# A change to a kernel

A Trainium2 kernel in Tile for eight cores. Each change is traced through the code before it is run; then its result is given, and at the end why.

## The inputs

From the reference program:

~~~python
kernel_name = 'mk_macaron_d1_jaxref_r8_19b785'
_drawn_inputs = setup_float32
def setup_float32(seed: int=0):
    np.random.seed(seed)
    _w = jnp.asarray
    def _L0_attn_setup():
        import jax, jax.numpy as jnp
        from jax import lax
        import numpy as np
        D_MODEL, D_INNER, D_STATE, D_CONV, DT_RANK = (128, 256, 16, 4, 64)
        B, L = (2, 128)
        key = jax.random.key(0)
        ks = jax.random.split(key, 10)
        s = lambda *sh: 1.0 / np.sqrt(sh[0])
        return {'x': jax.random.normal(ks[0], (B, L, D_MODEL), jnp.float32), 'W_in': jax.random.normal(ks[1], (D_MODEL, 2 * D_INNER), jnp.float32) * s(D_MODEL), 'conv_w': jax.random.normal(ks[2], (D_INNER, D_CONV), jnp.float32) * s(D_CONV), 'conv_b': jax.random.normal(ks[3], (D_INNER,), jnp.float32) * 0.1, 'W_x': jax.random.normal(ks[4], (D_INNER, DT_RANK + 2 * D_STATE), jnp.float32) * s(D_INNER), 'W_dt': jax.random.normal(ks[5], (DT_RANK, D_INNER), jnp.float32) * s(DT_RANK), 'b_dt': jax.random.uniform(ks[6], (D_INNER,), jnp.float32, -4.0, -2.0), 'A_log': jnp.log(jnp.broadcast_to(jnp.arange(1, D_STATE + 1, dtype=jnp.float32), (D_INNER, D_STATE))), 'D_param': jnp.ones((D_INNER,), jnp.float32), 'W_out': jax.random.normal(ks[7], (D_INNER, D_MODEL), jnp.float32) * s(D_INNER)}
    _L0_attn_in = _L0_attn_setup()
    def _L0_ffn_setup():
        import jax, jax.numpy as jnp
        import numpy as np
        B, S, H = (2, 128, 128)
        E, F = (8, 512)
        GATE_TEMP = 0.1
        key = jax.random.key(0)
        ks = jax.random.split(key, 6)
        s_h = 1.0 / np.sqrt(H)
        s_f = 1.0 / np.sqrt(F)
        return {'hidden_states': jax.random.normal(ks[0], (B, S, H), dtype=jnp.float32), 'w_router': jax.random.normal(ks[1], (H, E), dtype=jnp.float32) * s_h, 'w_gating': jax.random.normal(ks[2], (H, E), dtype=jnp.float32) * s_h, 'w_gate': jax.random.normal(ks[3], (E, H, F), dtype=jnp.float32) * s_h, 'w_up': jax.random.normal(ks[4], (E, H, F), dtype=jnp.float32) * s_h, 'w_down': jax.random.normal(ks[5], (E, F, H), dtype=jnp.float32) * s_f}
    _L0_ffn_in = _L0_ffn_setup()
    _d = {'L0_attn_x': _L0_attn_in['x'], 'L0_attn_W_in': _L0_attn_in['W_in'], 'L0_attn_conv_w': _L0_attn_in['conv_w'], 'L0_attn_conv_b': _L0_attn_in['conv_b'], 'L0_attn_W_x': _L0_attn_in['W_x'], 'L0_attn_W_dt': _L0_attn_in['W_dt'], 'L0_attn_b_dt': _L0_attn_in['b_dt'], 'L0_attn_A_log': _L0_attn_in['A_log'], 'L0_attn_D_param': _L0_attn_in['D_param'], 'L0_attn_W_out': _L0_attn_in['W_out'], 'L0_ffn_w_router': _L0_ffn_in['w_router'], 'L0_ffn_w_gating': _L0_ffn_in['w_gating'], 'L0_ffn_w_gate': _L0_ffn_in['w_gate'], 'L0_ffn_w_up': _L0_ffn_in['w_up'], 'L0_ffn_w_down': _L0_ffn_in['w_down']}
    _x0 = _d['L0_attn_x']
    _d['L0_attn_x'] = jax.random.normal(jax.random.fold_in(jax.random.key(0), 1), (4, 1024, 128), dtype=_x0.dtype)
    del _x0
    return _d
def setup_float32(seed=0):
    import zlib
    import numpy as np
    out = dict(_drawn_inputs(seed))
    spreads = {'L0_attn_D_param': (1.0, 0.2)}
    factors = {}
    for name, (base, spread) in spreads.items():
        noise = np.random.default_rng([zlib.crc32(name.encode()), seed]).standard_normal(out[name].shape)
        drawn = base * np.exp(spread * noise) if base else spread * noise
        out[name] = jnp.asarray(drawn.astype(out[name].dtype))
    for name, factor in factors.items():
        out[name] = (out[name] * factor).astype(out[name].dtype)
    return out
def setup_inputs():
    return {k: jnp.asarray(v).astype(jnp.bfloat16) for k, v in setup_float32(0).items()}
~~~

## The kernel

This version passes the check below.

~~~python
import functools
import math
import concourse.bass as bass
import concourse.tile as tile
from concourse import mybir
from concourse.libnrt import (
    TRN2_NUM_CORES_PER_NODE,
    PhysicalAddress,
    get_dma_mask_from_physical,
    logical_to_physical_core_id,
)
BF = mybir.dt.bfloat16
F32 = mybir.dt.float32
AF = mybir.ActivationFunctionType
OP = mybir.AluOpType
AX = mybir.AxisListType
ET = mybir.EngineType
NODE = TRN2_NUM_CORES_PER_NODE
NE, H, F, DI, NS = 8, 128, 512, 256, 16
NCH = 2
TC = 512
TO = 256
BOTH = ("core_a", "core_b")
def input_shard_spec():
    return {
        "L0_attn_x": (BOTH, None, None),
        "L0_attn_W_dt": (None, "hbm"),
        "L0_attn_b_dt": ("hbm",),
        "L0_attn_A_log": ("hbm", None),
        "L0_attn_D_param": ("hbm",),
    }
@functools.cache
def _phys(base, r, node_id_4):
    return logical_to_physical_core_id(base + r, node_id_4, trn_type="TRN2")
def _route(arm, to_rank, skip=0, count=16):
    base = arm.logical - arm.logical % 8
    dst = _phys(base, to_rank, arm.node_id_4)
    full = get_dma_mask_from_physical(int(arm) % NODE, dst)
    eng = [e for e in range(16) if full >> e & 1 and not skip >> e & 1][:count]
    assert len(eng) == count, (eng, count)
    mask = sum(1 << e for e in eng)
    return PhysicalAddress.from_phys(dst), mask
def _transfer(arm, to_rank, src, dst, sem, skip=0, count=8):
    pa, mask = _route(arm, to_rank, skip, count)
    return bass.RemoteDMATransfer(
        dma_engine_mask=mask,
        srcs=[src],
        dsts=[bass.Dst(dst, rid=pa.rid, pnc=pa.pnc, write_sem=sem.sem)],
        alu_op=bass.HOSTGEN_ALU_COPY,
    ), mask
def kernel(tc: tile.TileContext, ins: dict, outs: list) -> None:
    nc = tc.nc
    out = outs[0]
    I = {k.replace("L0_attn_", "").replace("L0_ffn_", ""): v for k, v in ins.items()}
    from contextlib import ExitStack
    with ExitStack() as es:
        P1 = es.enter_context(tc.sbuf_pool(name="const", bufs=1))
        silu_load = P1.tile([128, 3], F32, name="silu_load")
        W2 = es.enter_context(tc.sbuf_pool(name="work", bufs=2))
        W3 = es.enter_context(tc.sbuf_pool(name="work3", bufs=3))
        WA = es.enter_context(tc.sbuf_pool(name="decay", bufs=6))
        W4 = es.enter_context(tc.sbuf_pool(name="work4", bufs=4))
        WD = es.enter_context(tc.sbuf_pool(name="diags", bufs=7))
        PS = es.enter_context(tc.psum_pool(name="ps", bufs=2))
        PS1 = es.enter_context(tc.psum_pool(name="ps1", bufs=1))
        XN = [P1.tile([128, 16 + TC], BF, name=f"XN{c}") for c in range(NCH)]
        Y = [P1.tile([128, 2, TO], BF, name=f"Y{c}") for c in range(NCH)]
        G = [P1.tile([128, 8, 2 * H], BF, name=f"G{c}") for c in range(NCH)]
        for c in range(NCH):
            nc.gpsimd.memset(XN[c][:, 0:16], 0.0)
            nc.vector.memset(G[c][:].rearrange("p r f -> p (r f)").bitcast(F32), 0.0)
        cc = es.enter_context(
            tc.collective(
                replica_groups=[list(range(8))],
                shared_outs=[*(t[:] for t in XN), *(t[:] for t in Y), *(t[:] for t in G)],
                sems=3 * NCH,
            )
        )
        sem_x, sem_y, sem_g = cc.sems[0:NCH], cc.sems[NCH:2 * NCH], cc.sems[2 * NCH:3 * NCH]
        es.enter_context(tc.manual_schedule(engines={ET.Activation, ET.Pool, ET.PE}))
        pid = nc.sync.partition_id()
        hb = nc.sync.snap(pid % 2)
        xin = P1.tile([128, NCH, 2 * H], BF, name="xin")
        xv = I["x"][:, :, :].rearrange("b (c h p j) d -> (b h) p c (j d)", c=NCH, h=2, p=128, j=2)
        nc.sync.dma_start(out=xin[:], in_=xv[bass.ds(hb, 1), :, :, :].rearrange("h p c f -> p (h c) f"))
        wr = P1.tile([128, 2, NE], BF, name="wr")
        nc.scalar.dma_start(out=wr[:, 0, :], in_=I["w_router"][:, :])
        nc.scalar.dma_start(out=wr[:, 1, :], in_=I["w_gating"][:, :])
        wg = P1.tile([128, NE, F], BF, name="wg")
        wu = P1.tile([128, NE, F], BF, name="wu")
        wd = P1.tile([128, NE, 4, H], BF, name="wd")
        for e0, e1 in ((0, 1), (1, 2), (2, 4), (4, 8)):
            nc.sync.dma_start(out=wg[:, e0:e1, :], in_=I["w_gate"][e0:e1, :, :].rearrange("e h f -> h e f"))
            nc.sync.dma_start(out=wu[:, e0:e1, :], in_=I["w_up"][e0:e1, :, :].rearrange("e h f -> h e f"))
            nc.scalar.dma_start(
                out=wd[:, e0:e1].rearrange("p e c h -> p e (c h)"),
                in_=I["w_down"][e0:e1, :, :].rearrange("e (p c) h -> p e (c h)", c=4),
            )
        ohb = nc.sync.snap(1 - hb)
        win = P1.tile([128, 3, 128], BF, name="win")
        wiv = I["W_in"][:, :].rearrange("h (q d) -> q h d", d=128)
        cwv = I["conv_w"][:, :].rearrange("(q d) k -> q (d k)", q=2)
        cwb = P1.tile([128, 2, 128, 4], BF, name="cwb")
        cb = P1.tile([1, 2, 128], BF, name="cb")
        cbc = P1.tile([128, 2], BF, name="cbc")
        cbv = I["conv_b"][:].rearrange("(q d) -> q d", q=2)
        wx = P1.tile([128, 2, 96], BF, name="wx")
        wxv = I["W_x"][:, :].rearrange("(q d) c -> q d c", q=2)
        for i, r in ((0, hb), (1, ohb)):
            nc.sync.dma_start(out=win[:, i, :], in_=wiv[bass.ds(r, 1), :, :].rearrange("q h d -> h (q d)"))
            nc.sync.dma_start(
                out=cwb[:, i].rearrange("p d k -> p (d k)"),
                in_=cwv[bass.ds(r, 1), :].rearrange("q f -> (q f)").partition_broadcast(128),
            )
            nc.sync.dma_start(out=cb[:, i, :], in_=cbv[bass.ds(r, 1), :])
            nc.sync.dma_start(out=cbc[:, i:i + 1], in_=cbv[bass.ds(r, 1), :].rearrange("q d -> d q"))
            nc.sync.dma_start(out=wx[:, i, :], in_=wxv[bass.ds(r, 1), :, :].rearrange("q d c -> d (q c)"))
        nc.sync.dma_start(
            out=win[:, 2, :], in_=wiv[bass.ds(nc.sync.snap(hb + 2), 1), :, :].rearrange("q h d -> h (q d)")
        )
        wdt = P1.tile([64, 128], BF, name="wdt")
        nc.sync.dma_start(out=wdt[:], in_=I["W_dt"][:, :])
        bdt = P1.tile([128, 1], BF, name="bdt")
        nc.sync.dma_start(out=bdt[:], in_=I["b_dt"][:].rearrange("(d o) -> d o", o=1))
        alog = P1.tile([128, NS], BF, name="alog")
        nc.sync.dma_start(out=alog[:], in_=I["A_log"][:, :])
        dpb = P1.tile([128, 1], BF, name="dpb")
        nc.sync.dma_start(out=dpb[:], in_=I["D_param"][:].rearrange("(d o) -> d o", o=1))
        wo = P1.tile([128, 2, H], BF, name="wo")
        nc.sync.dma_start(out=wo[:], in_=I["W_out"][:, :].rearrange("(s d) h -> d s h", s=2))
        mhalf = P1.tile([128, 4], F32, name="mhalf")
        nc.gpsimd.memset(mhalf[:], -0.5)
        ident = P1.tile([128, 128], BF, name="ident")
        nc.gpsimd.memset(ident[:], 1.0)
        nc.gpsimd.affine_select(
            out=ident[:], in_=ident[:], pattern=[[1, 128]], compare_op=OP.is_equal, fill=0.0,
            base=0, channel_multiplier=-1,
        )
        base = P1.tile([128, 2, 2, NE], F32, name="base")
        nc.gpsimd.memset(base[:, :, 0], math.e)
        nc.gpsimd.memset(base[:, :, 1], math.exp(10.0))
        ones = P1.tile([1, TC], BF, name="ones")
        nc.gpsimd.memset(ones[:], 1.0)
        def diag(out, in_, n):
            nc.gpsimd.affine_select(
                out=out, in_=in_.unsqueeze(2).to_broadcast([128, n, 128]),
                pattern=[[0, n], [1, 128]], compare_op=OP.is_equal, fill=0.0, base=0, channel_multiplier=-1,
            )
        nc.scalar.activation(silu_load[:, 0:1], mhalf[:, 0:1], AF.Exp)
        def busy(lhs, rhs, n, cols):
            for i in range(n):
                nc.tensor.matmul(warm[:, 0:cols], lhs, rhs, start=True, stop=True)
        warm = PS1.tile([128, TC], F32, name="warm", tag="py")
        busy(ident[:], ident[:].unsqueeze(1).to_broadcast([128, 2, 128]), 22, 256)
        K = {}
        def variance(X):
            st = W2.tile([128, 2, 6], F32, name="st")
            mv = W2.tile([128, 2, 2], F32, name="mv")
            for j in range(2):
                nc.vector.bn_stats(st[:, j], X[:, j])
                nc.vector.bn_aggr(mv[:, j], st[:, j])
            ve = W2.tile([128, 2], F32, name="ve")
            nc.vector.tensor_scalar(ve[:], mv[:, :, 1], 1e-5, None, op0=OP.add)
            return mv, ve
        def rstd(V):
            rs = W2.tile([128, 2], F32, name="rs")
            nc.gpsimd.tensor_tensor(rs[:], V[1][:], mhalf[:, 0:2], op=OP.pow)
            return V[0], rs
        def normalize(X, V):
            mv, rs = V
            xn = W3.tile([128, 2, H], BF, name="xn")
            for j in range(2):
                nc.vector.tensor_scalar(
                    xn[:, j], X[:, j], mv[:, j, 0:1], rs[:, j:j + 1], op0=OP.subtract, op1=OP.mult
                )
            return xn
        def chain(shape, dt, name):
            if K.get("free"):
                return PS1.tile(shape, dt, name=name, tag="py")
            return PS.tile(shape, dt, name=name, tag="m")
        def transposed(xn):
            pt = chain([128, 2, 128], BF, "pt")
            for j in range(2):
                nc.tensor.transpose(pt[:, j], xn[:, j], ident[:])
            return pt
        def flip(P):
            P["pt"] = transposed(P["xn"])
        def flipped(P):
            P["xT"] = W2.tile([128, 2, 128], BF, name="xT")
            nc.vector.tensor_copy(P["xT"][:], P["pt"][:])
        def logits(P):
            xT = P["xT"]
            pl = chain([128, 2, 2, NE], F32, "pl")
            for j in range(2):
                nc.tensor.matmul(pl[:, j], xT[:, j], wr[:], start=True, stop=True)
            P["pl"] = pl
        def exponents(P):
            pl = P["pl"]
            mx = W2.tile([128, 2, 2], F32, name="mx")
            nc.vector.tensor_reduce(mx[:], pl[:], axis=AX.X, op=OP.max)
            lg = W2.tile([128, 2, 2, NE], F32, name="lg")
            nc.vector.tensor_tensor(
                lg[:], pl[:], mx[:].unsqueeze(3).to_broadcast([128, 2, 2, NE]), op=OP.subtract
            )
            P["lg"] = lg
        def exps(P, on_pool=False):
            lg = P["lg"]
            P["ex"] = ex = W2.tile([128, 2, 2, NE], F32, name="ex")
            if on_pool:
                nc.gpsimd.tensor_tensor(ex[:], base[:], lg[:], op=OP.pow)
            else:
                nc.scalar.activation(ex[:, :, 0], lg[:, :, 0], AF.Exp)
                nc.scalar.activation(ex[:, :, 1], lg[:, :, 1], AF.Exp, scale=10.0)
        def weigh(P):
            ex = P["ex"]
            sm = W2.tile([128, 2, 2], F32, name="sm")
            nc.vector.tensor_reduce(sm[:], ex[:], axis=AX.X, op=OP.add)
            pp = W2.tile([128, 2, NE], F32, name="pp")
            nc.vector.tensor_tensor(pp[:], ex[:, :, 0], ex[:, :, 1], op=OP.mult)
            sp = W2.tile([128, 2], F32, name="sp")
            nc.vector.tensor_reduce(sp[:], pp[:], axis=AX.X, op=OP.add)
            ss = W2.tile([128, 2], F32, name="ss")
            nc.vector.tensor_tensor(ss[:], sm[:, :, 0], sm[:, :, 1], op=OP.mult)
            nc.vector.scalar_tensor_tensor(ss[:], ss[:], 1e-9, sp[:], op0=OP.mult, op1=OP.add)
            rc = W2.tile([128, 2], F32, name="rc")
            nc.vector.reciprocal(rc[:], ss[:])
            cw = W2.tile([128, NE, 2], F32, name="cw")
            nc.vector.scalar_tensor_tensor(
                cw[:].rearrange("p e j -> p j e"), pp[:], 0.5, rc[:].unsqueeze(2).to_broadcast([128, 2, NE]),
                op0=OP.mult, op1=OP.mult,
            )
            raw = P["R"]
            dc = W2.tile([128, NE - 2, 2, 128], BF, name="dc")
            for ep in range(raw // 2, NE // 2):
                diag(
                    dc[:, 2 * ep - raw:2 * ep + 2 - raw].rearrange("p e j t -> p (e j) t"),
                    cw[:, 2 * ep:2 * ep + 2].rearrange("p e j -> p (e j)"), 4,
                )
            P["xe"] = W2.tile([128, NE - 2, TO], BF, name="xe")
            P.update(dc=dc, cw=cw)
        def scale(P, ep):
            raw = P["R"]
            if raw > 2:
                pb = PS1.tile([128, 2, 2, 128], F32, name="pb", tag="py")
            else:
                pb = PS.tile([128, 2, 2, 128], F32, name="pb", tag="m")
            for k in range(2):
                for j in range(2):
                    nc.tensor.matmul(pb[:, k, j], P["xn"][:, j], P["dc"][:, 2 * ep + k - raw, j], start=True, stop=True)
            P["pb", ep] = pb
        def scaled(P, ep):
            raw = P["R"]
            nc.scalar.copy(
                P["xe"][:, 2 * ep - raw:2 * ep + 2 - raw, :], P["pb", ep][:].rearrange("p k j t -> p k (j t)")
            )
        def ffn(P, X, hooks):
            xf = P["xT"][:].rearrange("p j t -> p (j t)")
            P["X"] = X
            hidden = {}
            raw = P["R"]
            def down(i):
                e, cp = divmod(i, 2)
                if i == 0:
                    P["both"] = PS1.tile([128, 2, 2, H], F32, name="acc")
                    P["acc"] = P["both"][:, 0]
                    P["raw", 0] = P["both"][:, 1]
                if 1 <= e < min(raw, 3) and cp == 0:
                    P["raw", e] = PS.tile([128, 2, H], F32, name="raw", tag="m")[:]
                if e == 3:
                    P["raw", 3] = P["both"][:, 1]
                to, first, last = (P["raw", e], e, e) if e < raw else (P["acc"], raw, NE - 1)
                for k in range(2):
                    c = 2 * cp + k
                    for j in range(2):
                        nc.tensor.matmul(
                            to[:, j], hidden[i][:, k, j * 128:(j + 1) * 128], wd[:, e, c, :],
                            start=(e == first and c == 0 and j == 0), stop=(e == last and c == 3 and j == 1),
                        )
            for i in range(2 * NE):
                e, cp = divmod(i, 2)
                for f in hooks.get(i, ()):
                    f()
                g = PS.tile([128, 2, TO], F32, name="g")
                u = PS.tile([128, 2, TO], F32, name="u")
                for k in range(2):
                    wsl = slice(2 * cp + k, F, 4)
                    nc.tensor.matmul(g[:, k], wg[:, e, wsl], xf, start=True, stop=True)
                for k in range(2):
                    wsl = slice(2 * cp + k, F, 4)
                    nc.tensor.matmul(
                        u[:, k], wu[:, e, wsl], xf if e < raw else P["xe"][:, e - raw, :], start=True, stop=True
                    )
                sg = W4.tile([128, 2, TO], BF, name="sg")
                nc.scalar.activation(sg[:], g[:], AF.Silu)
                hh = W4.tile([128, 2, TO], BF, name="hh")
                nc.vector.tensor_tensor(hh[:], u[:], sg[:], op=OP.mult)
                hidden[i] = hh
                if i >= 2:
                    down(i - 2)
                yield
            for i in (2 * NE - 2, 2 * NE - 1):
                down(i)
                yield
        def fold(P, e):
            R = W2.tile([128, 2, H], F32, name="XR")
            for j in range(2):
                nc.vector.scalar_tensor_tensor(
                    R[:, j], P["raw", e][:, j], P["cw"][:, e, j:j + 1], P["X"][:, j], op0=OP.mult, op1=OP.add
                )
            P["X"] = R[:]
        def back(P, R):
            nc.vector.tensor_tensor(R[:], P["acc"], P["X"], op=OP.add)
        def send_x(c, xn2):
            pt = transposed(xn2)
            xs = W2.tile([128, TO], BF, name="xs")
            nc.vector.tensor_copy(xs[:].rearrange("h (p j) -> h j p", j=2), pt[:])
            for arm in tc.SwitchCoreId([ET.Pool]):
                r = arm.logical % 8
                at = 16 + (r % 2) * TO
                t1, m1 = _transfer(arm, r, xs[:], XN[c][:, at:at + TO], sem_x[c])
                t2, m2 = _transfer(arm, r ^ 1, xs[:], XN[c][:, at:at + TO], sem_x[c], skip=m1)
                cc.remote_dma_fused([t1, t2])
        def mamba_setup():
            Aneg = P1.tile([128, NS], F32, name="Aneg")
            af = P1.tile([128, NS], F32, name="af")
            nc.gpsimd.tensor_copy(af[:], alog[:])
            nc.gpsimd.tensor_tensor(Aneg[:], base[:, 0, 0, 0:1].to_broadcast([128, NS]), af[:], op=OP.pow)
            nc.gpsimd.tensor_scalar(Aneg[:], Aneg[:], -1.0, None, op0=OP.mult)
            cbf = P1.tile([128, 2], F32, name="cbf")
            nc.gpsimd.tensor_copy(cbf[:], cbc[:])
            bdtf = P1.tile([128, 1], F32, name="bdtf")
            nc.gpsimd.tensor_copy(bdtf[:], bdt[:])
            diagD = P1.tile([128, 128], BF, name="diagD")
            nc.gpsimd.tensor_tensor(diagD[:], ident[:], dpb[:, 0:1].to_broadcast([128, 128]), op=OP.mult)
            wh = P1.tile([128, 3, 128], BF, name="wh")
            nc.gpsimd.tensor_scalar(wh[:], win[:], 0.5, None, op0=OP.mult)
            cbh = P1.tile([1, 2, 128], BF, name="cbh")
            nc.gpsimd.tensor_scalar(cbh[:], cb[:], 0.5, None, op0=OP.mult)
            wk = P1.tile([128, 2, 4, 128], BF, name="wk")
            for i in range(2):
                for k in range(4):
                    nc.gpsimd.tensor_tensor(wk[:, i, k, :], wh[:, i, :], cwb[:, i, :, k], op=OP.mult)
            K.update(Aneg=Aneg, bdtf=bdtf, diagD=diagD, wh=wh, cbh=cbh, cbf=cbf, wk=wk)
        def dt_weights():
            pw = PS.tile([64, 2, 128], BF, name="pw", tag="m")
            for i in range(2):
                nc.tensor.transpose(pw[:, i], wx[:, i, 0:64], ident[:])
            K["wxT"] = P1.tile([64, 2, 128], BF, name="wxT")
            nc.vector.tensor_copy(K["wxT"][:], pw[:])
        def dt_weights2():
            wxT = K["wxT"]
            pv = PS.tile([128, 2, 128], F32, name="pv", tag="m")
            for i in range(2):
                nc.tensor.matmul(pv[:, i], wxT[:, i], wdt[:], start=True, stop=True)
            wc = P1.tile([128, 2, 128], BF, name="wc")
            nc.vector.tensor_copy(wc[:], pv[:])
            K.update(wc=wc)
        def silu2(out, p, by_tanh, bias=0.0):
            if by_tanh:
                th = W2.tile([128, TC], BF, name="th")
                nc.scalar.activation(th[:], p[:], AF.Tanh)
                nc.vector.scalar_tensor_tensor(out, th[:], 1.0, p[:], op0=OP.add, op1=OP.mult)
            else:
                nc.scalar.activation(out, p[:], AF.Silu, scale=2.0, bias=bias)
        def prefix(c, S):
            xc = P1.tile([128, 2, TC], BF, name=f"xc{c}")
            sz = P1.tile([128, TC], BF, name=f"sz{c}")
            bc = P1.tile([128, 32, 4], BF, name=f"bc{c}")
            S.update(xc=xc, sz=sz, bc=bc, dg={})
            T = {}
            def arrive():
                cc.wait_inc(sem_x[c], 16, acquire=[XN[c][:, 16:16 + TC]])
                if c + 1 < NCH:
                    nc.gpsimd.tensor_copy(XN[c + 1][:, 13:16], XN[c][:, 16 + TC - 3:16 + TC])
            def conv(i, k0, k1):
                if k0 == 0:
                    T[i] = PS.tile([128, TC], F32, name="pc", tag="m")
                    if c:
                        nc.tensor.matmul(T[i][:], K["cbh"][:, i], ones[:], start=True, stop=False)
                for k in range(k0, k1):
                    nc.tensor.matmul(
                        T[i][:], K["wk"][:, i, k, :], XN[c][:, 13 + k:13 + k + TC],
                        start=(c == 0 and k == 0), stop=(k == 3),
                    )
            def act(i):
                silu2(xc[:, i], T[i], c > 0, 0.0 if c else K["cbf"][:, i:i + 1])
            def z():
                T[2] = PS.tile([128, TC], F32, name="pz", tag="m")
                nc.tensor.matmul(T[2][:], K["wh"][:, 2], XN[c][:, 16:16 + TC], start=True, stop=True)
            def actz():
                silu2(sz[:], T[2], False)
            def project_bc():
                pbc = PS.tile([128, 4, 32], F32, name="pbc", tag="m")
                for j in range(4):
                    for i in range(2):
                        nc.tensor.matmul(
                            pbc[:, j], xc[:, i, j * 128:(j + 1) * 128], wx[:, i, 64:96], start=(i == 0), stop=(i == 1)
                        )
                nc.vector.tensor_copy(bc[:].rearrange("p n j -> p j n"), pbc[:])
            def project_dt():
                S["pdt"] = PS.tile([128, TC], F32, name="pdt", tag="m")
                for i in range(2):
                    nc.tensor.matmul(S["pdt"][:], K["wc"][:, i], xc[:, i], start=(i == 0), stop=(i == 1))
            return {
                "arrive": arrive, "a": lambda: conv(0, 0, 2), "b": lambda: conv(0, 2, 4), "z": z, "actz": actz,
                "c": lambda: conv(1, 0, 2), "d": lambda: conv(1, 2, 4), "act0": lambda: act(0), "act1": lambda: act(1),
                "bc": project_bc, "dt": project_dt,
            }
        def bcdiag(S, k):
            dg = WD.tile([128, 2, 2, 4, 128], BF, name="dg")
            for w in range(2):
                diag(
                    dg[:, w].rearrange("p n j t -> p (n j) t"),
                    S["bc"][:, 16 * w + 2 * k:16 * w + 2 * k + 2, :].rearrange("p n j -> p (n j)"), 8,
                )
            S["dg"][k] = dg
        def steps(c, S):
            dt = P1.tile([128, TC], F32, name=f"dt{c}")
            nc.scalar.activation(dt[:], S["pdt"][:], AF.Softplus, bias=K["bdtf"][:, 0:1])
            dtx = W2.tile([128, TC], BF, name="dtx")
            nc.vector.tensor_tensor(dtx[:], dt[:], S["xc"][:, 0], op=OP.mult)
            S.update(dt=dt, dtx=dtx, dA={})
        def flip_dtx(c, S):
            ptx = PS.tile([128, 4, 128], BF, name="ptx", tag="m")
            for j in range(4):
                nc.tensor.transpose(ptx[:, j], S["dtx"][:, j * 128:(j + 1) * 128], ident[:])
            dtxT = P1.tile([128, 4, 128], BF, name=f"dtxT{c}")
            nc.vector.tensor_copy(dtxT[:], ptx[:])
            S["dtxT"] = dtxT
        def decay(S, n):
            dA = WA.tile([128, TC], F32, name="dA")
            nc.scalar.activation(dA[:], S["dt"][:], AF.Exp, scale=K["Aneg"][:, n:n + 1])
            S["dA"][n] = dA
        LEAD = 4
        def inputs(S, n):
            pb = PS.tile([128, 4, 128], F32, name="pB", tag="g")
            for j in range(4):
                nc.tensor.matmul(pb[:, j], S["dtxT"][:, j], S["dg"][n // 2][:, 0, n % 2, j], start=True, stop=True)
            S["pB", n] = pb
        def outputs(S, n):
            for j in range(4):
                nc.tensor.matmul(
                    S["py"][:, j * 128:(j + 1) * 128], S["hT", n][:, j], S["dg"][n // 2][:, 1, n % 2, j], start=False,
                    stop=(n == NS - 1 and j == 3),
                )
        def skip(c, S):
            S["py"] = PS1.tile([128, TC], F32, name="py", tag="py" if c else "acc")
            nc.tensor.matmul(S["py"][:], K["diagD"][:], S["xc"][:, 0], start=True, stop=False)
        def scans(hooks):
            inputs(S[0], 0)
            skip(0, S[0])
            for m in range(NCH * NS):
                c, n = divmod(m, NS)
                if n == 0:
                    S[c]["h"] = {}
                for f in hooks.get(m, ()):
                    f()
                if m + 1 < NCH * NS:
                    inputs(S[(m + 1) // NS], (m + 1) % NS)
                if c + 1 < NCH:
                    hc = P1.tile([128, TC], BF, name=f"h{c}_{n}")
                else:
                    hc = W3.tile([128, TC], BF, name="hc")
                S[c]["h"][n] = hc
                nc.vector.tensor_tensor_scan(
                    out=hc[:], data0=S[c]["dA"].pop(n)[:],
                    data1=S[c].pop(("pB", n))[:].rearrange("p j t -> p (j t)"),
                    initial=S[c - 1]["h"][n][:, TC - 1:TC] if c else 0.0, op0=OP.mult, op1=OP.add,
                )
                ph = PS.tile([128, 4, 128], BF, name="ph", tag="u")
                for j in range(4):
                    nc.tensor.transpose(ph[:, j], hc[:, j * 128:(j + 1) * 128], ident[:])
                if n + LEAD < NS:
                    decay(S[c], n + LEAD)
                hT = W4.tile([128, 4, 128], BF, name="hT")
                nc.scalar.copy(hT[:], ph[:])
                S[c]["hT", n] = hT
                if m >= 2:
                    outputs(S[(m - 2) // NS], (m - 2) % NS)
        def gate_y(S):
            S["yg"] = W2.tile([128, TC], BF, name="yg")
            nc.vector.tensor_tensor(S["yg"][:], S["py"][:], S["sz"][:], op=OP.mult)
        def send_y(c, S):
            yg = S["yg"]
            for arm in tc.SwitchCoreId([ET.Pool]):
                r = arm.logical % 8
                hbs = r % 2
                t1, m1 = _transfer(arm, r, yg[:, hbs * TO:(hbs + 1) * TO], Y[c][:, hbs], sem_y[c])
                t2, m2 = _transfer(arm, r ^ 1, yg[:, (1 - hbs) * TO:(2 - hbs) * TO], Y[c][:, hbs], sem_y[c], skip=m1)
                cc.remote_dma_fused([t1, t2])
        X2 = [P1.tile([128, 2, H], F32, name=f"X2_{c}") for c in range(NCH)]
        def project(c, X1):
            cc.wait_inc(sem_y[c], 16, acquire=[Y[c][:]])
            po = chain([128, 2, H], F32, "po")
            for j in range(2):
                for s in range(2):
                    nc.tensor.matmul(po[:, j], Y[c][:, s, j:TO:2], wo[:, s], start=(s == 0), stop=(s == 1))
            nc.vector.tensor_tensor(X2[c][:], po[:], X1[:], op=OP.add)
        ov = out[:, :, :].rearrange("b (c h p j) d -> c h p b (j d)", c=NCH, h=2, p=128, j=2)
        def send_out(c, P):
            X3 = P1.tile([128, 2, H], BF, name=f"X3_{c}")
            back(P, X3)
            for arm in tc.SwitchCoreId([ET.Pool]):
                r = arm.logical % 8
                t1, _ = _transfer(arm, 0, X3[:].rearrange("p j d -> p (j d)"), G[c][:, r], sem_g[c], count=8)
                cc.remote_dma_fused([t1])
        def store(c):
            for arm in tc.SwitchCoreId([ET.Pool]):
                if arm.logical % 8 == 0:
                    cc.wait_inc(sem_g[c], 8 * 8, acquire=[G[c][:]])
            gv = G[c][:].rearrange("p (b h) f -> h p b f", h=2)
            nc.sync.dma_start(out=ov[c, 0], in_=gv[0])
            (nc.scalar if c == NCH - 1 else nc.sync).dma_start(out=ov[c, 1], in_=gv[1])
        xin4 = xin[:].rearrange("p c (j d) -> p c j d", j=2)
        X1 = [P1.tile([128, 2, H], F32, name=f"X1_{c}") for c in range(NCH)]
        S = [{}, {}]
        def at(f, *args):
            return functools.partial(f, *args)
        def run(gen, n=18):
            for _ in range(n):
                next(gen, None)
        def silu_table(i):
            nc.scalar.activation(silu_load[:, i:i + 1], mhalf[:, 0:1], AF.Silu)
        P = [{"R": 2}, {"R": 2}, {"R": 2}, {"R": 4}]
        ordered = ExitStack()
        ordered.enter_context(tc.manual_schedule(engines={ET.DVE}))
        V = [variance(xin4[:, c]) for c in range(NCH)]
        V = [rstd(v) for v in V]
        P[0]["xn"] = normalize(xin4[:, 0], V[0])
        flip(P[0])
        flipped(P[0])
        logits(P[0])
        exponents(P[0])
        exps(P[0])
        silu_table(1)
        weigh(P[0])
        def second():
            P[1]["xn"] = normalize(xin4[:, 1], V[1])
            flip(P[1])
            flipped(P[1])
        def second_logits():
            logits(P[1])
            exponents(P[1])
        f1a = ffn(P[0], xin4[:, 0], {
            1: [second], 2: [at(scale, P[0], 1), second_logits], 3: [at(scaled, P[0], 1), at(exps, P[1], True)],
            4: [at(scale, P[0], 2)], 5: [at(scaled, P[0], 2), at(fold, P[0], 0)], 6: [at(scale, P[0], 3)],
            7: [at(scaled, P[0], 3), at(fold, P[0], 1)], 9: [mamba_setup], 11: [dt_weights], 13: [dt_weights2],
            15: [at(weigh, P[1])],
        })
        run(f1a, 2)
        busy(ident[:], P[0]["xT"][:].rearrange("p j t -> p (j t)"), 4, 256)
        run(f1a, 14)
        pre = prefix(0, S[0])
        N = {}
        def residual(c):
            back(P[c], X1[c])
            N["v", c] = variance(X1[c])
        def norm2(c):
            N[c] = normalize(X1[c], rstd(N["v", c]))
        f1b = ffn(P[1], xin4[:, 1], {
            0: [at(scale, P[1], 1)], 1: [at(scaled, P[1], 1)], 2: [at(residual, 0)],
            3: [at(norm2, 0), at(scale, P[1], 2)], 4: [at(scaled, P[1], 2), at(fold, P[1], 0)],
            5: [lambda: send_x(0, N[0])], 6: [at(scale, P[1], 3), at(fold, P[1], 1)],
            7: [at(scaled, P[1], 3)], 8: [pre["arrive"], pre["a"]], 9: [pre["b"], pre["c"]],
            10: [pre["d"], pre["act0"]], 11: [pre["act1"], pre["z"]],
            12: [pre["actz"], pre["bc"]], 13: [at(bcdiag, S[0], 0)], 14: [at(bcdiag, S[0], 1), pre["dt"]],
            15: [at(bcdiag, S[0], 2)],
        })
        run(f1b, 1)
        run(f1a, 1)
        run(f1b, 1)
        run(f1a, 1)
        run(f1b, 14)
        ordered.close()
        steps(0, S[0])
        run(f1b, 2)
        flip_dtx(0, S[0])
        residual(1)
        bcdiag(S[0], 3)
        for n in range(LEAD):
            decay(S[0], n)
        norm2(1)
        bcdiag(S[0], 4)
        pre = prefix(1, S[1])
        def f2_residual(c):
            project(c, X1[c])
            N["f", c] = variance(X2[c])
        def f2_rstd(c):
            N["f", c] = rstd(N["f", c])
        def f2_norm(c):
            P[2 + c]["xn"] = normalize(X2[c][:], N["f", c])
        scans({
            3: [lambda: send_x(1, N[1]), at(bcdiag, S[0], 5)], 4: [at(bcdiag, S[0], 6)],
            5: [at(bcdiag, S[0], 7), pre["arrive"], pre["a"]], 6: [pre["b"]], 7: [pre["act0"], pre["c"]],
            8: [pre["d"]], 9: [pre["act1"]], 11: [pre["bc"], at(bcdiag, S[1], 0)],
            12: [pre["dt"], at(steps, 1, S[1]), at(bcdiag, S[1], 1)],
            13: [at(decay, S[1], 0)], 14: [at(decay, S[1], 1), at(bcdiag, S[1], 2)],
            15: [at(flip_dtx, 1, S[1]), at(decay, S[1], 2), at(decay, S[1], 3)],
            16: [at(skip, 1, S[1]), at(bcdiag, S[1], 3)], 18: [at(gate_y, S[0]), at(send_y, 0, S[0]), at(bcdiag, S[1], 4)],
            20: [at(bcdiag, S[1], 5)], 21: [at(f2_residual, 0)], 22: [at(f2_rstd, 0), at(f2_norm, 0), at(bcdiag, S[1], 6)],
            24: [at(bcdiag, S[1], 7)], 26: [at(flip, P[2]), at(flipped, P[2])], 27: [at(logits, P[2]), at(exponents, P[2])],
            29: [at(exps, P[2]), at(weigh, P[2]), at(silu_table, 2)],
        })
        K["free"] = True
        ordered = tc.manual_schedule(engines={ET.DVE})
        es.enter_context(ordered)
        def early(c):
            send_out(c, P[2 + c])
        f2a = ffn(P[2], X2[0][:], {
            0: [pre["z"], pre["actz"]],
            1: [at(outputs, S[1], NS - 2), at(outputs, S[1], NS - 1), at(gate_y, S[1]), at(send_y, 1, S[1])],
            2: [at(scale, P[2], 1)], 3: [at(scaled, P[2], 1)],
            4: [at(scale, P[2], 2), at(fold, P[2], 0), at(f2_residual, 1), at(f2_rstd, 1)], 5: [at(scaled, P[2], 2), at(f2_norm, 1)],
            6: [at(scale, P[2], 3), at(fold, P[2], 1), at(flip, P[3]), at(flipped, P[3])],
            7: [at(scaled, P[2], 3), at(logits, P[3]), at(exponents, P[3]), at(exps, P[3], True)],
        })
        run(f2a, 16)
        f2b = ffn(P[3], X2[1][:], {
            2: [at(early, 0)], 3: [at(weigh, P[3])], 5: [at(fold, P[3], 0), at(scale, P[3], 2)],
            6: [at(fold, P[3], 1), at(scaled, P[3], 2)], 7: [at(scale, P[3], 3)],
            8: [at(scaled, P[3], 3), at(fold, P[3], 2)], 10: [at(fold, P[3], 3)],
            9: [at(store, 0)],
        })
        run(f2b, 1)
        run(f2a, 1)
        run(f2b, 1)
        run(f2a, 1)
        run(f2b)
        send_out(1, P[3])
        store(1)
~~~

## The check

Each version is built for the chip and then run in the instruction-level simulator with its race detector on. The run must end, and the outputs must be finite and agree with the reference within bounds. A version can fail by a data race, a semaphore race, a deadlock, NaN or inf, wrong values, a read of memory that it has not written, or a refusal by the build. The simulator fills memory that was never written with NaN and refuses most reads of bytes that still belong to an earlier tile. Tile gives a tile its slot at its first write; tiles of one tag take their slots in the order in which the code first writes them, while other ready work may be reordered; a deadlock over slots is found when the kernel is built. The race detector takes semaphore waits and drains, with what follows from them, as order. Queue order serves between TensorE's matmuls and transposes, except in the row-tile case below; on another engine it does not order a compute instruction's write after an earlier compute instruction's read, whatever the distance. It also counts as data races, when nothing orders them, two engines on one PSUM bank and 32-partition quadrant, reads included; two matmuls from different row tiles of one tiling mode into one bank and quadrant; and two Pool instructions in which different Q7 cores both read or both write the same 16 partitions, the cores being counted from each operand's start partition. A wait on an engine's compute instruction covers its earlier compute instructions. Most reads of SBUF or PSUM bytes last written under another tensor's name are refused, padding included.

## Change 1, to the kernel above

~~~diff
--- before.py
+++ after.py
@@ -151,7 +151,7 @@
             for i in range(n):
                 nc.tensor.matmul(warm[:, 0:cols], lhs, rhs, start=True, stop=True)
         warm = PS1.tile([128, TC], F32, name="warm", tag="py")
-        busy(ident[:], ident[:].unsqueeze(1).to_broadcast([128, 2, 128]), 22, 256)
+        busy(ident[:], ident[:].unsqueeze(1).to_broadcast([128, 2, 128]), 27, 256)
         K = {}
         def variance(X):
             st = W2.tile([128, 2, 6], F32, name="st")
@@ -302,11 +302,11 @@
                 down(i)
                 yield
         def fold(P, e):
+            T = W2.tile([128, 2, H], F32, name="XT")
+            for j in range(2):
+                nc.scalar.activation(T[:, j], P["raw", e][:, j], AF.Copy, scale=P["cw"][:, e, j:j + 1])
             R = W2.tile([128, 2, H], F32, name="XR")
-            for j in range(2):
-                nc.vector.scalar_tensor_tensor(
-                    R[:, j], P["raw", e][:, j], P["cw"][:, e, j:j + 1], P["X"][:, j], op0=OP.mult, op1=OP.add
-                )
+            nc.gpsimd.tensor_tensor(R[:], T[:], P["X"], op=OP.add)
             P["X"] = R[:]
         def back(P, R):
             nc.vector.tensor_tensor(R[:], P["acc"], P["X"], op=OP.add)
@@ -521,34 +521,37 @@
                 next(gen, None)
         def silu_table(i):
             nc.scalar.activation(silu_load[:, i:i + 1], mhalf[:, 0:1], AF.Silu)
-        P = [{"R": 2}, {"R": 2}, {"R": 2}, {"R": 4}]
+        P = [{"R": 2}, {"R": 4}, {"R": 4}, {"R": 4}]
         ordered = ExitStack()
         ordered.enter_context(tc.manual_schedule(engines={ET.DVE}))
         V = [variance(xin4[:, c]) for c in range(NCH)]
         V = [rstd(v) for v in V]
+        def more(n):
+            busy(ident[:], ident[:].unsqueeze(1).to_broadcast([128, 2, 128]), n, 256)
         P[0]["xn"] = normalize(xin4[:, 0], V[0])
         flip(P[0])
+        more(3)
         flipped(P[0])
         logits(P[0])
+        more(8)
         exponents(P[0])
         exps(P[0])
         silu_table(1)
+        P[1]["xn"] = normalize(xin4[:, 1], V[1])
+        flip(P[1])
         weigh(P[0])
+        flipped(P[1])
         def second():
-            P[1]["xn"] = normalize(xin4[:, 1], V[1])
-            flip(P[1])
-            flipped(P[1])
-        def second_logits():
             logits(P[1])
             exponents(P[1])
         f1a = ffn(P[0], xin4[:, 0], {
-            1: [second], 2: [at(scale, P[0], 1), second_logits], 3: [at(scaled, P[0], 1), at(exps, P[1], True)],
+            2: [at(scale, P[0], 1), second], 3: [at(scaled, P[0], 1), at(exps, P[1], True)],
             4: [at(scale, P[0], 2)], 5: [at(scaled, P[0], 2), at(fold, P[0], 0)], 6: [at(scale, P[0], 3)],
             7: [at(scaled, P[0], 3), at(fold, P[0], 1)], 9: [mamba_setup], 11: [dt_weights], 13: [dt_weights2],
-            15: [at(weigh, P[1])],
+            14: [at(weigh, P[1])],
         })
         run(f1a, 2)
-        busy(ident[:], P[0]["xT"][:].rearrange("p j t -> p (j t)"), 4, 256)
+        more(9)
         run(f1a, 14)
         pre = prefix(0, S[0])
         N = {}
@@ -558,11 +561,10 @@
         def norm2(c):
             N[c] = normalize(X1[c], rstd(N["v", c]))
         f1b = ffn(P[1], xin4[:, 1], {
-            0: [at(scale, P[1], 1)], 1: [at(scaled, P[1], 1)], 2: [at(residual, 0)],
-            3: [at(norm2, 0), at(scale, P[1], 2)], 4: [at(scaled, P[1], 2), at(fold, P[1], 0)],
-            5: [lambda: send_x(0, N[0])], 6: [at(scale, P[1], 3), at(fold, P[1], 1)],
-            7: [at(scaled, P[1], 3)], 8: [pre["arrive"], pre["a"]], 9: [pre["b"], pre["c"]],
-            10: [pre["d"], pre["act0"]], 11: [pre["act1"], pre["z"]],
+            2: [at(residual, 0)], 3: [at(norm2, 0)], 4: [at(fold, P[1], 0), at(scale, P[1], 2)],
+            5: [at(scaled, P[1], 2), lambda: send_x(0, N[0])], 6: [at(fold, P[1], 1), at(scale, P[1], 3)],
+            7: [at(scaled, P[1], 3)], 8: [at(fold, P[1], 2), pre["arrive"], pre["a"]], 9: [pre["b"], pre["c"]],
+            10: [at(fold, P[1], 3), pre["d"], pre["act0"]], 11: [pre["act1"], pre["z"]],
             12: [pre["actz"], pre["bc"]], 13: [at(bcdiag, S[0], 0)], 14: [at(bcdiag, S[0], 1), pre["dt"]],
             15: [at(bcdiag, S[0], 2)],
         })
@@ -598,8 +600,8 @@
             15: [at(flip_dtx, 1, S[1]), at(decay, S[1], 2), at(decay, S[1], 3)],
             16: [at(skip, 1, S[1]), at(bcdiag, S[1], 3)], 18: [at(gate_y, S[0]), at(send_y, 0, S[0]), at(bcdiag, S[1], 4)],
             20: [at(bcdiag, S[1], 5)], 21: [at(f2_residual, 0)], 22: [at(f2_rstd, 0), at(f2_norm, 0), at(bcdiag, S[1], 6)],
-            24: [at(bcdiag, S[1], 7)], 26: [at(flip, P[2]), at(flipped, P[2])], 27: [at(logits, P[2]), at(exponents, P[2])],
-            29: [at(exps, P[2]), at(weigh, P[2]), at(silu_table, 2)],
+            24: [at(bcdiag, S[1], 7)], 25: [at(flip, P[2]), at(flipped, P[2])], 26: [at(logits, P[2]), at(exponents, P[2])],
+            28: [at(exps, P[2]), at(weigh, P[2]), at(silu_table, 2)],
         })
         K["free"] = True
         ordered = tc.manual_schedule(engines={ET.DVE})
@@ -609,14 +611,14 @@
         f2a = ffn(P[2], X2[0][:], {
             0: [pre["z"], pre["actz"]],
             1: [at(outputs, S[1], NS - 2), at(outputs, S[1], NS - 1), at(gate_y, S[1]), at(send_y, 1, S[1])],
-            2: [at(scale, P[2], 1)], 3: [at(scaled, P[2], 1)],
-            4: [at(scale, P[2], 2), at(fold, P[2], 0), at(f2_residual, 1), at(f2_rstd, 1)], 5: [at(scaled, P[2], 2), at(f2_norm, 1)],
-            6: [at(scale, P[2], 3), at(fold, P[2], 1), at(flip, P[3]), at(flipped, P[3])],
-            7: [at(scaled, P[2], 3), at(logits, P[3]), at(exponents, P[3]), at(exps, P[3], True)],
+            4: [at(fold, P[2], 0)],
+            5: [at(scale, P[2], 2), at(f2_residual, 1), at(f2_rstd, 1)], 6: [at(scaled, P[2], 2), at(fold, P[2], 1), at(f2_norm, 1)],
+            7: [at(scale, P[2], 3), at(flip, P[3]), at(flipped, P[3])], 8: [at(scaled, P[2], 3), at(fold, P[2], 2)],
+            9: [at(logits, P[3]), at(exponents, P[3]), at(exps, P[3], True)], 10: [at(fold, P[2], 3)],
         })
         run(f2a, 16)
         f2b = ffn(P[3], X2[1][:], {
-            2: [at(early, 0)], 3: [at(weigh, P[3])], 5: [at(fold, P[3], 0), at(scale, P[3], 2)],
+            2: [at(early, 0)], 3: [at(weigh, P[3])], 4: [at(fold, P[3], 0)], 5: [at(scale, P[3], 2)],
             6: [at(fold, P[3], 1), at(scaled, P[3], 2)], 7: [at(scale, P[3], 3)],
             8: [at(scaled, P[3], 3), at(fold, P[3], 2)], 10: [at(fold, P[3], 3)],
             9: [at(store, 0)],
~~~

### Trace

1. Hunks in order.
 - `busy(..., 27, 256)`: five more warming matmuls into `warm`, `PS1` tag "py".
 - `fold`: the DVE op becomes two ACT `activation(... AF.Copy, scale=...)` into a new tile `XT` (W2, 1 KiB per partition per slot) and a Pool add into `XR`.
 - `P = [{"R": 2}, {"R": 4}, {"R": 4}, {"R": 4}]`: P[1] and P[2] go from 2 to 4, which moves the tags of `pb`, the number of `raw` tiles, the `dc`/`xe` indices and the start flags.
 - `more(n)`: extra matmuls into `warm`. The normalize/flip of P[1] moves ahead of `f1a`; `weigh(P[1])` moves to 14.
 - `f1b` hooks: the ep 1 scale is gone, and folds 2 and 3 are added.
 - `scans` hooks: flip, logits and exps of P[2] move one step earlier.
 - `f2a` hooks: the ep 1 scale is gone, scales move to 5 and 7, `f2_residual(1)` to 5, flip of P[3] to 7, its logits to 9, folds 2 and 3 are added.
 - `f2b`: fold 0 moves from 5 to 4.

2. Warming matmuls: `warm` is [128, 512] F32, one bank, and is never read. `more(9)` is its last writer, after `run(f1a, 2)`. The next tile of tag "py" is `pb` in `f1b`, emitted later, so no use of `warm` follows it. Both are TensorE writes over full rows, and queue order serves.

3. Are the operands of `fold` legal? The source `P["raw", e][:, j]` is PSUM F32 read by ACT. The scale is a [128, 1] F32 column of `cw`, a pointer scale, which the Trainium skill's ScalarE page lists as an operand of ACTIVATE. The Pool add reads `T` and `P["X"]`: `xin4[:, c]` or `X2[0][:]` at first, then an `XR`, all SBUF. No Pool operand is in PSUM. `T` is written in both halves before the add reads it. `XT` has two slots, and each one's only reader is emitted in the same call.

4. Does R = 4 break the accumulation in `both`? It is [128, 2, 2, 128] F32, exactly one bank, with acc in the first half and raw 0 and raw 3 in the second.
 - `down(0)`, at i = 2, starts raw 0. `down(1)`, at i = 3, ends it.
 - `down(6)`, at i = 8, starts raw 3 over the same half. Fold 0 sits at hook 4 in `f1b`, `f2a` and `f2b`, after the group's end and before the overwrite.
 - `down(8)`, at i = 10, starts acc with e = 4. Its start clears the bank's bits but not the data, as the Trainium skill's PSUM page says, and raw 3 ended with `down(7)` at i = 9. Fold 3 at hook 10 comes before `down(8)`.
 The values hold; the order between ACT and PE comes from Tile's dependencies.

5. `dc` and `xe` for R = 4: `weigh` runs ep = 2, 3 and writes `dc` entries 0 to 3. `scale(P, 2)` and `scale(P, 3)` read entries 0 to 3, `scaled` writes `xe` 0 to 3, and `u` for e = 4..7 reads `xe` 0 to 3. In `f1b`, `xe` 0,1 come at hook 5 and 2,3 at hook 7; the first uses are i = 8 and i = 12. In `f2a` they come at 6 and 8, with the same uses. The dropped ep 1 scale is not needed, because experts 2 and 3 are now raw. Nothing is read unwritten.

6. The early part, tag "m" (two slots): pt(P0), pl(P0), pt(P1) are each read by `flipped` or `exponents`. `flipped(P[1])` follows `weigh(P[0])` on DVE, and nothing that `weigh` needs depends on pt(P1). In `f1a` the sequence is pb1, pl(P1), pb2, raw1, pb3: pb2 and raw1 want the slots of pb1 (read at hook 3) and pl (read at 2), pb3 wants pb2's (read at 5). No stall becomes a cycle.

7. `f1b`, tag "m": raw1 (i = 4), raw2 (i = 6), pc0 (hook 8), pc1 (hook 9), pz (11), pbc (12). pc0 wants raw1, folded at hook 6; pc1 wants raw2, folded at hook 8; pz wants pc0, read by act0 at 10; pbc wants pc1, read by act1 at 11. Every release is emitted before the taker. Tag "py" in `f1b`: pb(ep 2) at 4, read at 5; pb(ep 3) at 6, read at 7. K["free"] is unset here, so `chain` does not take "py".

8. The scans: `skip(1)` takes "py" at m = 16, long after pb(ep 3) was read. pt and pl of P[2] at 25 and 26 go to "m", each read by DVE in the same or the next call. No difficulty shows.

9. `f2a`, tag "py", where `PS1` has `bufs=1`. `K["free"] = True` is set before it, so `chain` gives `PS1.tile(..., tag="py")`. With P[2]["R"] = 4, `if raw > 2:` puts `pb` into the same tag; at R = 2 it went to `PS` tag "m". Does a second "py" tile get written while one still awaits its reader?
 - Hook 1: `gate_y(S[1])` reads `py`, which then frees the slot.
 - Hook 5: `at(scale, P[2], 2)` writes pb(ep 2) in the slot. Its only reader is `scaled(P[2], 2)`, which is at hook 6.
 - Still hook 5: `at(f2_residual, 1)` calls `project(1, ...)`, whose `po = chain([128, 2, H], F32, "po")` is also "py". Its first matmul needs the one slot, so it waits for pb's release, and so for `nc.scalar.copy` in `scaled`.

10. Can that copy run first? PE and Activation are under `tc.manual_schedule(engines={ET.Activation, ET.Pool, ET.PE})`, so each keeps the written order.
 - PE: pb matmuls, po matmuls (blocked), then g and u of i = 5.
 - ACT: sg of i = 4, then `nc.scalar.activation(sg[:], g[:], AF.Silu)` of i = 5, then the copy of `scaled` at hook 6.
 sg(5) needs g(5), which stands behind po on PE. po needs the copy, which stands behind sg(5) on ACT. The cycle is po → copy → sg(5) → g(5) → po, on every schedule.

11. Hook 7 repeats it: `scale(P[2], 3)` fills "py", `flip(P[3])` takes "py" through `chain`, and `scaled(P[2], 3)` is only at hook 8. `f2b` has no such pair, since its `scale`/`scaled` at 5/6 and 7/8 have no `chain` call between them.

12. Weighing: operands, accumulation groups, indices and the earlier slot traffic close. The cycle of step 10 depends on no timing, and it stands in the slot allocation, which is worked out when the kernel is built, before any value could be compared. The forecast is a deadlock over the single "py" slot at hook 5 of `f2a`, found by the build.

Verdict before the run: it deadlocks (chance of passing: 3 in 100).

### Result

The version deadlocked.

~~~text
concourse.bass_interp.DeadlockException: Deadlock detected!
Tile po_3895 (needed by I-3896, InstMatmult from kernel.py::497) is waiting for a slot of tag 'py' of pool 'ps1' (bufs=1); all of that tag's slots are held by pb_3889.
If the tiles on a line above must be live at the same time, raise bufs= for their tag or give some of them another tag.
Core 0, ins I-3897, InstMatmult from kernel.py::497 deadlocked waiting for instruction I-3896, InstMatmult from kernel.py::497 to start in instruction I-3897
Core 0, ins I-3898, InstMatmult from kernel.py::497 deadlocked waiting for instruction I-3897, InstMatmult from kernel.py::497 to start in instruction I-3898
Core 0, ins I-3900, InstTensorTensor from kernel.py::498 deadlocked waiting for instruction I-3899, InstMatmult from kernel.py::497 to complete in instruction I-3900
Core 0, ins I-3900, InstTensorTensor from kernel.py::498 deadlocked waiting for instruction I-3897, InstMatmult from kernel.py::497 to complete in instruction I-3900
Core 0, ins I-3903, InstBNStats from kernel.py::160 deadlocked waiting for instruction I-3900, InstTensorTensor from kernel.py::498 to complete in instruction I-3903
Core 0, ins I-3904, InstBNStatsAggregate from kernel.py::161 deadlocked waiting for instruction I-3903, InstBNStats from kernel.py::160 to complete in instruction I-3904
Core 0, ins I-3905, InstBNStats from kernel.py::160 deadlocked waiting for instruction I-3900, InstTensorTensor from kernel.py::498 to complete in instruction I-3905
Core 0, ins I-3905, InstBNStats from kernel.py::160 deadlocked waiting for instructi
~~~

## Why change 1 failed

Another version passed the same check. Against the failing version:

~~~diff
--- before.py
+++ after.py
@@ -611,10 +611,10 @@
         f2a = ffn(P[2], X2[0][:], {
             0: [pre["z"], pre["actz"]],
             1: [at(outputs, S[1], NS - 2), at(outputs, S[1], NS - 1), at(gate_y, S[1]), at(send_y, 1, S[1])],
-            4: [at(fold, P[2], 0)],
-            5: [at(scale, P[2], 2), at(f2_residual, 1), at(f2_rstd, 1)], 6: [at(scaled, P[2], 2), at(fold, P[2], 1), at(f2_norm, 1)],
-            7: [at(scale, P[2], 3), at(flip, P[3]), at(flipped, P[3])], 8: [at(scaled, P[2], 3), at(fold, P[2], 2)],
-            9: [at(logits, P[3]), at(exponents, P[3]), at(exps, P[3], True)], 10: [at(fold, P[2], 3)],
+            3: [at(scale, P[2], 2)], 4: [at(scaled, P[2], 2), at(scale, P[2], 3), at(fold, P[2], 0)],
+            5: [at(scaled, P[2], 3), at(f2_residual, 1), at(f2_rstd, 1)], 6: [at(fold, P[2], 1), at(f2_norm, 1)],
+            7: [at(flip, P[3]), at(flipped, P[3])], 8: [at(fold, P[2], 2), at(logits, P[3]), at(exponents, P[3]), at(exps, P[3], True)],
+            10: [at(fold, P[2], 3)],
         })
         run(f2a, 16)
         f2b = ffn(P[3], X2[1][:], {
~~~

The message names the pair: `po_3895` waits for the one slot of tag 'py' in pool 'ps1' (bufs=1), held by `pb_3889`.

In `f2a`, hook 5 emits `at(scale, P[2], 2)` and then `at(f2_residual, 1)`. With `{"R": 4}` for P[2], the branch `if raw > 2:` puts `pb` into `PS1` tag "py". `K["free"]` is already True, so `chain` puts `po` there too.

The only reader of `pb` is the `nc.scalar.copy` of `scaled`, written at hook 6. PE and Activation keep written order under `tc.manual_schedule`. On ACT the Silu of i = 5 precedes that copy; it needs g of i = 5, which on PE follows `po`. So `po` waits for the copy, the copy for the Silu, the Silu for g, and g for `po`. The message prints the slot leg; the ACT leg follows from the code.

The passing kernel had the same straddle, scale at 4 and scaled at 5 with `f2_residual` between, but `{"R": 2}` sent `pb` to `PS` tag "m".

The repair scales at 3 and 4 and copies at 4 and 5, so `at(scaled, P[2], 3)` stands before `at(f2_residual, 1)`. That cures the order; nothing is silenced. The rule, with `bufs=1` one slot per tag, held until its last reader ran, comes from the code and the message.

On a chip. The build stops while the instructions are being ordered, so no program exists and nothing reaches a chip.

The trace in hindsight. The forecast was right. Steps 9 and 10 decided it: they name the held `pb`, the waiting `po` and the four-link cycle through g and the Silu, and the message prints the same two tiles.

Step 3's "`xin4[:, c]` or `X2[0][:]` at first" leaves out `X2[1][:]`, which `f2b` passes for P[3]; it is SBUF as well, so the closing holds. Step 7's list of tag "m" in `f1b` leaves out the `pt` that `send_x(0, N[0])` takes through `chain` at hook 5, between raw1 and raw2, and `pdt` at hook 14; step 6's list for `f1a` likewise leaves out `pw` at 11 and `pv` at 13. `pt` is read by the `tensor_copy` in the same call, and `pdt`, `pw` and `pv` take the slots of `pz`, pb3 and raw1, whose reads are written earlier, so both closings hold.

Step 11's second straddle, `scale(P[2], 3)` before `flip(P[3])` at hook 7 with its copy at 8, follows from the code but is not run, since the build stopped at hook 5. The passing version lacks it: both copies precede the flip. That version's pass also settles the rewritten `fold`, which it keeps.

To carry over. When a parameter moves a tile to a tag with one slot, list every other tile of that tag written between its write and its reader, and follow the reader's in-order engine back: if it waits on work that `tc.manual_schedule` keeps behind that other tile's writer, the build deadlocks.
